# A change to a kernel

A Trainium2 kernel in Tile. Each change is traced through the code before it is run; then its result is given, and at the end why.

## The inputs

From the reference program:

~~~python
kernel_name = 'mk_seq_preln_d1_jaxref_r4_3f6865'
~~~

The reference program's inputs, by name, type and shape:

~~~text
L0_attn_x: float32 [8, 1024, 256]
L0_attn_Wq: float32 [256, 256]
L0_attn_bq: float32 [256]
L0_attn_Wk: float32 [256, 256]
L0_attn_bk: float32 [256]
L0_attn_Wv: float32 [256, 256]
L0_attn_bv: float32 [256]
L0_attn_Wo: float32 [256, 256]
L0_attn_bo: float32 [256]
L0_attn_dp_w1: float32 [256, 128]
L0_attn_dp_b1: float32 [128]
L0_attn_ln_g: float32 [128]
L0_attn_ln_b: float32 [128]
L0_attn_dp_w2: float32 [128, 1]
L0_attn_dp_b2: float32 [1]
L0_attn_g_w1: float32 [1, 16]
L0_attn_g_b1: float32 [16]
L0_attn_g_w2: float32 [16, 1]
L0_attn_g_b2: float32 [1]
L0_ffn_gate_w: float32 [8, 256]
L0_ffn_gate_bias: float32 [8]
L0_ffn_w1: float32 [8, 128, 256]
L0_ffn_w2: float32 [8, 256, 128]
L0_ffn_w3: float32 [8, 128, 256]
L0_ffn_shared_gate_w: float32 [256, 256]
L0_ffn_shared_up_w: float32 [256, 256]
L0_ffn_shared_down_w: float32 [256, 256]
~~~

## The kernel

This version passes the check below. Parts that the changes do not touch are left out, as marked.

~~~python
from collections import deque
from contextlib import ExitStack
import concourse.bass as bass
import concourse.tile as tile
from concourse import mybir
from concourse._compat import with_exitstack
from concourse.masks import make_identity
F32 = mybir.dt.float32
F32R = mybir.dt.float32r
BF16 = mybir.dt.bfloat16
I32 = mybir.dt.int32
AF = mybir.ActivationFunctionType
ALU = mybir.AluOpType
AX = mybir.AxisListType
# ... lines 15 to 21 stand in the diff
NG, HG, HP = 4, 4, 32
NT = S // P
KC = E // P
H1 = 128
GH = 16
NE, FF, SH = 8, 128, 256
# ... lines 28 to 39 stand in the diff
NP3 = 3
# ... lines 41 to 46 stand in the diff
for _n, _k in _VEC:
    VEC[_n] = (NVEC, NVEC + _k)
    NVEC += _k
@with_exitstack
def layer_kernel(ctx: ExitStack, tc: tile.TileContext, x, wqk, bqk, wvh, wo, vec,
                 gate_w, we, out):
    nc = tc.nc
    const = ctx.enter_context(tc.tile_pool(name="const", bufs=1))
    stat = ctx.enter_context(tc.tile_pool(name="stat", bufs=2))
    dram = ctx.enter_context(tc.tile_pool(name="dram", bufs=1, space=DRAM))
    ident = const.tile([P, P], F32, name="ident")
    make_identity(nc, ident)
    nhalf = const.tile([P, NT], F32, name="nhalf")
    nc.gpsimd.memset(nhalf, -0.5)
    before = const.tile([P, NE, NE], F32, name="before")
    nc.gpsimd.memset(before, 1.0)
    nc.gpsimd.affine_select(out=before, in_=before, pattern=[[1, NE], [-1, NE]],
                            compare_op=ALU.is_gt, fill=0.0, base=0, channel_multiplier=0)
    def rows(ap):
        return ap.rearrange("(c p) m -> p c m", p=P)
    def half(ap, m):
        b, hf = divmod(m, 2)
        return ap[b, hf * HB : (hf + 1) * HB, :].rearrange("(t p) e -> p t e", p=P)
    vec_sb = const.tile([P, NVEC], F32, name="vec_sb")
    nc.scalar.dma_start(vec_sb, vec.partition_broadcast(P))
    def par(name):
        a, z = VEC[name]
        return vec_sb[:, a:z]
    def moments(src, n, name, tag, pool):
        st = stat.tile([P, n, 6], F32, name=f"st_{name}", tag="st")
        mv = stat.tile([P, n, 2], F32, name=f"mv_{name}", tag="mv")
        for t in range(n):
            nc.vector.bn_stats(st[:, t, :], src[:, t, :])
        for t in range(n):
            nc.vector.bn_aggr(mv[:, t, :], st[:, t, :])
        ss = pool.tile([P, 2, n], F32, name=f"ss_{name}", tag=tag)
        nc.vector.tensor_scalar(ss[:, 0], mv[:, :, 1], EPS, None, ALU.add)
        nc.gpsimd.tensor_tensor(ss[:, 0], ss[:, 0], nhalf[:, :n], ALU.pow)
        nc.vector.scalar_tensor_tensor(ss[:, 1], mv[:, :, 0], -1.0, ss[:, 0], ALU.mult, ALU.mult)
        return ss
    def normed(dst, src, ss, t):
        nc.scalar.activation(dst, src, AF.Identity, bias=ss[:, 1, t : t + 1], scale=ss[:, 0, t : t + 1])
    def layer_norm(src, dst, n, name):
        ss = moments(src, n, name, "ss", stat)
        for t in range(n):
            normed(dst[:, t, :], src[:, t, :], ss, t)
    def three(ps, w, x, n=KC):
        k = 0
        for c in range(n):
            (wh, wl), (xh, xl) = w(c), x(c)
            for a, v in ((wh, xh), (wh, xl), (wl, xh)):
                nc.tensor.matmul(ps, lhsT=a, rhs=v, start=(k == 0), stop=(k == 3 * n - 1))
                k += 1
    def cut(ps, pool, shape, name, tag):
        hi = pool.tile(shape, F32R, name=f"{name}_h", tag=f"{tag}_h")
        lo = pool.tile(shape, F32R, name=f"{name}_l", tag=f"{tag}_l")
# ... lines 103 to 120 stand in the diff
    nc.gpsimd.memset(maskw, 0.0)
    nc.gpsimd.affine_select(out=maskw, in_=maskw, pattern=[[-1, HB]], compare_op=ALU.is_ge,
                            fill=MASKED, base=HB - P, channel_multiplier=1)
    def split_weights(src, n, m, name):
        raw = exq.tile([P, n, m], F32, name=f"raw_{name}", tag="ex")
        nc.scalar.dma_start(raw, src)
        hi = acon.tile([P, n, m], F32R, name=f"hi_{name}")
        lo = acon.tile([P, n, m], F32R, name=f"lo_{name}")
        nc.scalar.copy(hi, raw)
        nc.gpsimd.tensor_tensor(lo, raw, hi.bitcast(F32), ALU.subtract)
        return hi, lo
    wqk_s = split_weights(rows(wqk), KC, 2 * E, "wqk")
    bqk_sb = acon.tile([P, 4], F32, name="bqk_sb")
    nc.scalar.dma_start(bqk_sb, bqk)
# ... lines 135 to 169 stand in the diff
    for q, k in zip(qst, kst):
        nc.vector.memset(q[KQ:], 0.0)
        nc.gpsimd.memset(k[KQ:], 1.0)
    vs = [acon.tile([P, NT, NH, DH + 1], F32, name=f"v{n}") for n in range(2)]
    for v in vs:
# ... lines 175 to 181 stand in the diff
        dr = stat.tile([P, NT], F32, name=f"dr_{b}", tag="dr")
        for hf in range(2):
            xb = one.tile([P, 4, E], F32, name=f"x_{b}_{hf}", tag="x")
            nc.sync.dma_start(xb, half(x, 2 * b + hf))
            yield
            layer_norm(xb, xb, 4, f"x{b}_{hf}")
            yield
            xh = one.tile([P, KC, HB], F32R, name=f"xh_{b}_{hf}", tag="xh")
            xl = one.tile([P, KC, HB], F32R, name=f"xl_{b}_{hf}", tag="xl")
            for c in range(KC):
                pt = ps_ms.tile([P, HB], F32, name=f"pt_{b}_{hf}_{c}", tag="ms")
                for t in range(4):
                    nc.tensor.transpose(pt[:, t * P : (t + 1) * P], xb[:, t, c * P : (c + 1) * P], ident)
                nc.scalar.copy(xh[:, c, :], pt)
                nc.vector.tensor_tensor(xl[:, c, :], pt, xh[:, c, :].bitcast(F32), ALU.subtract)
                yield
            for j in (2, 0, 3, 1):
                col = slice(j * P, (j + 1) * P)
                pp = ps_ms.tile([P, HB], F32, name=f"pp_{b}_{hf}_{j}", tag="ms")
                three(pp, lambda c: (wqk_s[0][:, c, col], wqk_s[1][:, c, col]),
                      lambda c: (xh[:, c, :], xl[:, c, :]), KC)
                pr = two.tile([P, NP3, HB], BF16, name=f"pr_{b}_{hf}_{j}", tag="pr")
                rest = one.tile([P, HB], F32, name=f"rest_{b}_{hf}_{j}", tag="rest")
                bias = bqk_sb[:, j : j + 1]
                nc.scalar.activation(pr[:, 0, :], pp, AF.Identity, bias=bias)
                nc.vector.scalar_tensor_tensor(rest, pp, bias, pr[:, 0, :], ALU.add, ALU.subtract)
                nc.scalar.copy(pr[:, 1, :], rest)
                nc.gpsimd.tensor_tensor(pr[:, 2, :], rest, pr[:, 1, :], ALU.subtract)
# ... lines 210 to 215 left out
                pv = ps_ms.tile([P, E + H1], F32, name=f"pv_{b}_{n}", tag="ms")
# ... lines 217 to 223 left out
            def wide(name):
# ... lines 225 to 234 left out
        def small(name):
            return par(name).unsqueeze(1).broadcast_to([P, NT, GH])
# ... lines 237 to 243 left out
        nc.scalar.activation(gate, gate, AF.Tanh, bias=par("g_b2"))
# ... lines 245 to 252 left out
    def load(b, g):
        qs, ks = stacks(b, g)
        r = slice((g % 2) * HG * DH, (g % 2 + 1) * HG * DH)
        for dst, part, j in ((ks, KPART, 2 + g // 2), (qs, QPART, g // 2)):
            src = parts_of[b][j][r].rearrange("(i d) k s -> d k i s", d=DH)
            for n, k in enumerate(part):
                nc.scalar.dma_start(dst[n * DH : (n + 1) * DH], src[:, k])
    def maxima(b, g):
# ... lines 261 to 263 left out
        for t in range(NT):
# ... lines 265 to 274 left out
            for i in range(HG):
# ... lines 276 to 280 left out
                if (t % 4, i) == (3, HG - 1):
                    hf = t // 4
                    shift(b, g, hf, mx[:, :, 4 * hf : 4 * hf + 4], m2[:, :, 4 * hf : 4 * hf + 4])
                yield
    def shift(b, g, hf, mx, m2):
        qs, _ = stacks(b, g)
# ... lines 287 to 295 left out
        pt = ps_ms.tile([P, P], BF16, name=f"mt_{b}_{g}_{hf}", tag="ms")
# ... lines 297 to 302 left out
    def exponentials(b, g, qh, t, nxt):
# ... lines 304 to 306 left out
        ex = exq.tile([P, HG, HB], F32, name=f"ex_{b}_{g}_{qh}_{t}", tag="ex")
        for i in range(HG):
            sc = ps_ex.tile([P, HB], F32, name=f"sk_{b}_{g}_{qh}_{t}_{i}", tag="ex")
# ... lines 310 to 313 left out
        if c0 == t * P:
            nc.gpsimd.affine_select(out=ex[:, :, :P], in_=ex[:, :, :P], pattern=[[0, HG], [1, P]],
                                    compare_op=ALU.is_ge, fill=0.0, base=0, channel_multiplier=-1)
# ... lines 317 to 322 left out
    def normalise(b, g, qh):
# ... lines 324 to 326 left out
        if g == 0:
            o_of[b, qh] = one.tile([P, 4, NH, DH], F32, name=f"o_{b}_{qh}", tag=f"o{qh}")
        o = o_of[b, qh]
        pn = ps_ms.tile([P, 4, HG, HP], F32, name=f"pn_{b}_{g}_{qh}", tag="ms")
        for t in range(4):
            nc.tensor.transpose(pn[:, t], avs[:, t * P : (t + 1) * P], ident)
        rec = two.tile([P, 4, HG, 1], F32, name=f"rec_{b}_{g}_{qh}", tag="rec")
        nc.vector.reciprocal(rec, pn[:, :, :, 0:1])
        for t in range(4):
            nc.vector.tensor_tensor(o[:, t, g * HG : (g + 1) * HG, :], pn[:, t, :, 1 : DH + 1],
                                    rec[:, t].broadcast_to([P, HG, DH]), ALU.mult)
        yield
    def project(b):
        ss_of[b] = []
        for hf in range(2):
            xr = one.tile([P, 4, E], F32, name=f"xr_{b}_{hf}", tag="xr")
            nc.sync.dma_start(xr, half(x, 2 * b + hf))
            nc.gpsimd.tensor_tensor(xr, xr, par("bo").unsqueeze(1).broadcast_to([P, 4, E]), ALU.add)
            oT = one.tile([P, KC, HB], F32, name=f"oT_{b}_{hf}", tag="oT")
            o = o_of[b, hf].rearrange("p t h d -> p t (h d)")
            for c in range(KC):
                pt = ps_ms.tile([P, HB], F32, name=f"po_{b}_{hf}_{c}", tag="ms")
                for t in range(4):
                    nc.tensor.transpose(pt[:, t * P : (t + 1) * P], o[:, t, c * P : (c + 1) * P], ident)
                nc.scalar.copy(oT[:, c, :], pt)
            yield
            for t2 in range(2):
                po = ps_ms.tile([P, 2, E], F32, name=f"pw_{b}_{hf}_{t2}", tag="ms")
                for t in range(2):
                    tok = slice((2 * t2 + t) * P, (2 * t2 + t + 1) * P)
                    for c in range(KC):
                        nc.tensor.matmul(po[:, t, :], lhsT=oT[:, c, tok], rhs=wo_sb[:, c, :],
                                         start=(c == 0), stop=(c == KC - 1))
# ... lines 360 to 574 stand in the diff
    class Background:
        def __init__(self):
            self.queue = deque()
            self.pending = 0.0
        def add(self, gen, rate, first=False):
            (self.queue.appendleft if first else self.queue.append)((gen, rate))
        def step(self):
            if not self.queue:
                self.pending = 0.0
                return
            self.pending += self.queue[0][1]
            while self.pending >= 1 and self.queue:
                self.pending -= 1
                self.piece()
        def piece(self):
            try:
                next(self.queue[0][0])
            except StopIteration:
                self.queue.popleft()
# ... lines 594 to 600 stand in the diff
    load(0, 0)
    load(0, 1)
    run(maxima(0, 0))
    for k, (b, g) in enumerate(units):
        if g == 0 and b + 1 < B:
            far.add(prologue(b + 1), PROLOGUE_RATE)
        nxt = maxima(*units[k + 1]) if k + 1 < len(units) else iter(())
        late = deque()
        def weigh_next():
            qh, t, ex = late.popleft()
            weigh(b, g, qh, t, ex)
            if t == ORDER[qh][-1]:
                gen = normalise(b, g, qh)
                next(gen)
                near.add(gen, 1, True)
        for n, (qh, t) in enumerate(STEPS):
            late.append((qh, t, exponentials(b, g, qh, t, nxt)))
            if len(late) > LAG:
# ... lines 619 to 625 stand in the diff
                load(*units[k + 2])
        while late:
            weigh_next()
        run(nxt)
# ... lines 630 to 636 stand in the diff
    from concourse.bass_utils import run_bass_kernel_spmd
    def attn(name):
        return np.asarray(inputs["L0_attn_" + name])
    def ffn(name):
        return np.asarray(inputs["L0_ffn_" + name])
    vec = {k: (ffn(k) if k == "gate_bias" else attn(k)).reshape(-1) for k, _ in _VEC}
    w1, w3 = (np.concatenate([ffn(r), ffn("shared_" + s).reshape(-1, FF, E)]) for r, s in (("w1", "gate_w"), ("w3", "up_w")))
    w2 = np.concatenate([ffn("w2"), ffn("shared_down_w").reshape(E, -1, FF).transpose(1, 0, 2)])
    w13 = np.concatenate([w1.transpose(0, 2, 1), w3.transpose(0, 2, 1)], axis=2)
    arrays = {
        "x": attn("x"),
        "wqk": np.concatenate([attn("Wq"), attn("Wk")], axis=1),
        "bqk": np.concatenate([attn("bq"), attn("bk")]).reshape(4, P).T,
        "wvh": np.concatenate([attn("Wv"), attn("dp_w1")], axis=1),
        "wo": attn("Wo"),
        "vec": np.concatenate([vec[k] for k, _ in _VEC]),
        "gate_w": ffn("gate_w").T,
        "we": np.concatenate([w13.reshape(NX, KC, P, 2 * FF).transpose(0, 2, 1, 3).reshape(NX, P, KC * 2 * FF),
                              w2.transpose(0, 2, 1)], axis=2),
# ... lines 656 to 658 left out
    for name, a in arrays.items():
        a = np.ascontiguousarray(a)
        feed[f"in_{name}"] = a
        args.append(nc.dram_tensor(f"in_{name}", a.shape, mybir.dt.from_np(a.dtype), kind="ExternalInput").ap())
    args.append(nc.dram_tensor("out", (B, S, E), F32, kind="ExternalOutput").ap())
# ... lines 664 to 667 left out
~~~

## The check

Each version is built for the chip and then run in the instruction-level simulator with its race detector on. The run must end, and the outputs must be finite and agree with the reference within bounds. A version can fail by a data race, a semaphore race, a deadlock, NaN or inf, wrong values, a read of memory that it has not written, or a refusal by the build. The simulator fills memory that was never written with NaN and refuses most reads of bytes that still belong to an earlier tile. Tile gives a tile its slot at its first write; tiles of one tag take their slots in the order in which the code first writes them, while other ready work may be reordered; a deadlock over slots is found when the kernel is built.

## Change 1, to the kernel above

~~~diff
--- before.py
+++ after.py
@@ -15,7 +15,6 @@
 PSUM = bass.MemoryType.PSUM
 DRAM = bass.MemoryType.DRAM
 P = 128
-LOG_P = 7
 HB = 512
 B, S, E = 8, 1024, 256
 NH, DH = 16, 16
@@ -28,12 +27,13 @@
 EPS = 1e-5
 DATA = mybir.DependencyInfo(mybir.DependencyClass.Sync, mybir.DependencyReason.DATA)
 NX = NE + SH // FF
-SETTLE = 10
+GROUPS = ((0, 1, 2, 3), (4, 5), (6, 7))
+LOG_BS = 8
+BS = 1 << LOG_BS
+LOADS = 4
 LAG = 2
 PROLOGUE_RATE = 1.0
-FFN_RATE = 2.5
 WE = KC * 2 * FF + E
-NBLK = ((2 * S + NE * (P - 1)) // P + 1) // 2 * 2
 ORDER = ((0, 1, 2, 3), (4, 0, 5, 1, 6, 2, 7, 3))
 MASKED = -1e30
 LOWEST = -3e38
@@ -41,6 +41,8 @@
 QPART = (0, 0, 0, 1, 1, 2)
 KPART = (0, 1, 2, 0, 1, 0)
 KQ = len(QPART) * DH
+def nblk(g):
+    return (2 * S * len(GROUPS[g]) + NE * (BS - 1)) // BS
 _VEC = [("dp_b1", H1), ("ln_g", H1), ("ln_b", H1), ("dp_w2", H1), ("g_w1", GH), ("g_b1", GH),
         ("g_w2", GH), ("bo", E), ("bv", E), ("gate_bias", NE), ("dp_b2", 1), ("g_b2", 1)]
 VEC, NVEC = {}, 0
@@ -103,18 +105,20 @@
         nc.scalar.copy(hi, ps)
         nc.vector.tensor_tensor(lo, ps, hi.bitcast(F32), ALU.subtract)
         return hi, lo
-    acon = ctx.enter_context(tc.tile_pool(name="acon", bufs=1))
-    two = ctx.enter_context(tc.tile_pool(name="two", bufs=2))
-    exq = ctx.enter_context(tc.tile_pool(name="exq", bufs=3))
-    one = ctx.enter_context(tc.tile_pool(name="one", bufs=1))
-    fw = ctx.enter_context(tc.tile_pool(name="fw", bufs=2))
-    fx = ctx.enter_context(tc.tile_pool(name="fx", bufs=1))
-    fwt = ctx.enter_context(tc.tile_pool(name="fwt", bufs=3))
-    adr = ctx.enter_context(tc.tile_pool(name="adr", bufs=2, space=DRAM))
-    ps_ex = ctx.enter_context(tc.tile_pool(name="ps_ex", bufs=2, space=PSUM))
-    ps_mx = ctx.enter_context(tc.tile_pool(name="ps_mx", bufs=3, space=PSUM))
-    ps_av = ctx.enter_context(tc.tile_pool(name="ps_av", bufs=1, space=PSUM))
-    ps_ms = ctx.enter_context(tc.tile_pool(name="ps_ms", bufs=2, space=PSUM))
+    x1s = [dram.tile([NT, P, E], F32, name=f"x1_{b}") for b in range(B)]
+    xn_d = [dram.tile([nblk(g) * BS, E], F32, name=f"xn_d{g}") for g in range(len(GROUPS))]
+    y_d = [dram.tile([nblk(g) * BS, E], F32, name=f"y_d{g}") for g in range(len(GROUPS))]
+    ss_of = {}
+    att = ExitStack()
+    acon = att.enter_context(tc.tile_pool(name="acon", bufs=1))
+    two = att.enter_context(tc.tile_pool(name="two", bufs=2))
+    exq = att.enter_context(tc.tile_pool(name="exq", bufs=3))
+    one = att.enter_context(tc.tile_pool(name="one", bufs=1))
+    adr = att.enter_context(tc.tile_pool(name="adr", bufs=2, space=DRAM))
+    ps_ex = att.enter_context(tc.tile_pool(name="ps_ex", bufs=2, space=PSUM))
+    ps_mx = att.enter_context(tc.tile_pool(name="ps_mx", bufs=3, space=PSUM))
+    ps_av = att.enter_context(tc.tile_pool(name="ps_av", bufs=1, space=PSUM))
+    ps_ms = att.enter_context(tc.tile_pool(name="ps_ms", bufs=2, space=PSUM))
     ident_b = acon.tile([P, P], BF16, name="ident_b")
     make_identity(nc, ident_b)
     maskw = acon.tile([P, HB], BF16, name="maskw")
@@ -135,35 +139,6 @@
     wvh_s = split_weights(rows(wvh), KC, E + H1, "wvh")
     wo_sb = acon.tile([P, KC, E], F32, name="wo_sb")
     nc.scalar.dma_start(wo_sb, rows(wo))
-    gw_s = split_weights(rows(gate_w), KC, NE, "gw")
-    wtab = dram.tile([NX * P, 2, WE], F32, name="wtab")
-    for e in range(NX):
-        raw = exq.tile([P, WE], F32, name=f"raw_e{e}", tag="ex")
-        nc.scalar.dma_start(raw, we[e])
-        nc.gpsimd.tensor_scalar(raw[:, KC * 2 * FF :], raw[:, KC * 2 * FF :], 0.5, None, ALU.mult)
-        wt = fwt.tile([P, 2, WE], F32R, name=f"wt_e{e}", tag="wt")
-        nc.scalar.copy(wt[:, 0], raw)
-        nc.gpsimd.tensor_tensor(wt[:, 1], raw, wt[:, 0].bitcast(F32), ALU.subtract)
-        nc.scalar.dma_start(wtab[e * P : (e + 1) * P], wt.bitcast(F32))
-    earlier = acon.tile([P, P], BF16, name="earlier")
-    nc.gpsimd.memset(earlier, 1.0)
-    nc.gpsimd.affine_select(out=earlier, in_=earlier, pattern=[[1, P]], compare_op=ALU.is_gt, fill=0.0,
-                            base=0, channel_multiplier=-1)
-    ones = acon.tile([P, P], BF16, name="ones")
-    nc.gpsimd.memset(ones, 1.0)
-    starts = acon.tile([1, NBLK], F32, name="starts")
-    for j in range(NBLK):
-        nc.gpsimd.memset(starts[:, j : j + 1], float(j * P))
-    x1s = [dram.tile([NT, P, E], F32, name=f"x1_{b}") for b in range(B)]
-    xn_s = [dram.tile([NT, P, E], F32, name=f"xn_{b}") for b in range(B)]
-    xn_d = [dram.tile([NBLK * P, E], F32, name=f"xn_d{n}") for n in range(2)]
-    y_d = [dram.tile([NBLK * P, E], F32, name=f"y_d{n}") for n in range(2)]
-    zero = exq.tile([P, HG * HB], F32, name="zero", tag="ex")
-    nc.gpsimd.memset(zero, 0.0)
-    for d in xn_d:
-        for j in range(0, NBLK, 8):
-            n = min(8, NBLK - j)
-            nc.scalar.dma_start(d[j * P : (j + n) * P].rearrange("(p j) e -> p (j e)", p=P), zero[:, : n * E])
     NS = 3
     qst = [acon.tile([P, HG, S], BF16, name=f"qst{n}") for n in range(NS)]
     kst = [acon.tile([P, HG, S], BF16, name=f"kst{n}") for n in range(NS)]
@@ -175,7 +150,7 @@
         nc.gpsimd.memset(v[:, :, :, 0:1], 1.0)
     av = ps_av.tile([P, HB], F32, name="av")
     nc.vector.memset(av, 0.0)
-    parts_of, o_of, ss_of = {}, {}, {}
+    parts_of, o_of = {}, {}
     def prologue(b):
         parts_of[b] = [adr.tile([P, NP3, S], BF16, name=f"pd_{b}_{j}", tag=f"pd{j}") for j in range(4)]
         v = vs[b % 2]
@@ -360,215 +335,8 @@
                 nc.vector.tensor_tensor(xr[:, 2 * t2 : 2 * t2 + 2, :], xr[:, 2 * t2 : 2 * t2 + 2, :], po, ALU.add)
                 yield
             nc.sync.dma_start(x1s[b][4 * hf : 4 * hf + 4].rearrange("t p e -> p t e"), xr)
-            ss_of[b].append(moments(xr, 4, f"y{b}_{hf}", f"ssy{hf}", fw))
-            yield
-        ffn.add(shared(b), FFN_RATE)
-    def pair(tag, name):
-        return fw.tile([P, 2, E], F32, name=f"{tag}_{name}", tag=tag)
-    def turned(src, n, name, tag):
-        pt = ps_ms.tile([P, n, P], F32, name=f"pt_{name}", tag="ms")
-        for c in range(n):
-            nc.tensor.transpose(pt[:, c, :], src[:, c * P : (c + 1) * P], ident)
-        return cut(pt, fx if tag == "xt" else fw, [P, n, P], name, tag)
-    def hidden(xts, wts, name):
-        pg = ps_ms.tile([P, 2, 2, FF], F32, name=f"pg_{name}", tag="ms")
-        for k, (xt, wt) in enumerate(zip(xts, wts)):
-            w13 = wt[:, :, : KC * 2 * FF].rearrange("p k (c m) -> p k c m", c=KC)
-            three(pg[:, k], lambda c: (xt[0][:, c], xt[1][:, c]), lambda c: (w13[:, 0, c], w13[:, 1, c]))
-        th = fw.tile([P, 2, FF], F32, name=f"th_{name}", tag="th")
-        nc.scalar.activation(th, pg[:, :, 0], AF.Tanh, scale=0.5)
-        hd = fw.tile([P, 2, FF], F32, name=f"hd_{name}", tag="hd")
-        nc.vector.scalar_tensor_tensor(hd, th, 1.0, pg[:, :, 0], ALU.add, ALU.mult)
-        nc.vector.tensor_tensor(hd, hd, pg[:, :, 1], ALU.mult)
-        yield
-        return turned(hd.rearrange("p k m -> p (k m)"), 2, f"h{name}", "ht")
-    def expert(at, name):
-        wt = fwt.tile([P, 2, WE], F32R, name=f"wt_{name}", tag="wt")
-        nc.sync.dma_start(wt.bitcast(F32), wtab[at])
-        return wt
-    def chunked(xt, k):
-        return tuple(part[:, KC * k : KC * (k + 1)] for part in xt)
-    def two_tiles(ap, n):
-        return ap[n : n + 2].rearrange("t p e -> p t e")
-    def shared(b):
-        sig = fw.tile([P, NT, NE], F32, name=f"sig_{b}", tag="sig")
-        wts = [expert(slice((NE + k) * P, (NE + k + 1) * P), f"s{b}_{k}") for k in range(NX - NE)]
-        for n in range(0, NT, 2):
-            name = f"s{b}_{n}"
-            xr = pair("xr", name)
-            nc.sync.dma_start(xr, two_tiles(x1s[b], n))
-            yield
-            xn = pair("xn", name)
-            for t in range(2):
-                normed(xn[:, t], xr[:, t], ss_of[b][n // 4], n % 4 + t)
-            xt = turned(xn.rearrange("p t e -> p (t e)"), 2 * KC, f"x{name}", "xt")
-            yield
-            nc.sync.dma_start(two_tiles(xn_s[b], n), xn)
-            pl = ps_ms.tile([P, 2, NE], F32, name=f"pl_{name}", tag="ms")
-            for t in range(2):
-                three(pl[:, t], lambda c: (xt[0][:, KC * t + c], xt[1][:, KC * t + c]), lambda c: (gw_s[0][:, c], gw_s[1][:, c]))
-            nc.scalar.activation(sig[:, n : n + 2, :], pl, AF.Exp, scale=-1.0)
-            yield
-            hts = []
-            for t in range(2):
-                hts.append((yield from hidden([chunked(xt, t)] * 2, wts, f"{name}_{t}")))
-                yield
-            py = ps_ms.tile([P, 2, E], F32, name=f"py_{name}", tag="ms")
-            for t in range(2):
-                three(py[:, t], lambda c: (hts[t][0][:, c], hts[t][1][:, c]),
-                      lambda c: (wts[c][:, 0, KC * 2 * FF :], wts[c][:, 1, KC * 2 * FF :]), NX - NE)
-            nc.vector.tensor_tensor(xr, xr, py, ALU.add)
-            yield
-            nc.sync.dma_start(two_tiles(x1s[b], n), xr)
-        yield from routed(b, sig)
-    def top2(val, n, name):
-        full = [P, NT, n, n]
-        other, own = val.unsqueeze(2).broadcast_to(full), val.unsqueeze(3).broadcast_to(full)
-        ahead = one.tile(full, BF16, name=f"ahead_{name}", tag=f"ahead{n}")
-        equal = one.tile(full, BF16, name=f"equal_{name}", tag=f"equal{n}")
-        nc.vector.tensor_tensor(ahead, other, own, ALU.is_gt)
-        nc.vector.tensor_tensor(equal, other, own, ALU.is_equal)
-        nc.vector.tensor_tensor(equal, equal, before[:, :n, :n].unsqueeze(1).broadcast_to(full), ALU.mult)
-        nc.vector.tensor_tensor(ahead, ahead, equal, ALU.add)
-        rank = one.tile([P, NT, n], F32, name=f"rank_{name}", tag=f"rank{n}")
-        nc.vector.tensor_reduce(rank, ahead, AX.X, ALU.add)
-        nc.vector.tensor_scalar(rank, rank, 2.0, None, ALU.is_lt)
-        return rank
-    def running(src, shape, axis, name):
-        sh = 1
-        while sh < shape[axis]:
-            dst = one.tile(shape, F32, name=f"run_{name}_{sh}", tag=f"run{axis}_{sh}")
-            at = lambda a, z: tuple(slice(a, z) if k == axis else slice(None) for k in range(len(shape)))
-            nc.vector.tensor_copy(dst[at(0, sh)], src[at(0, sh)])
-            nc.vector.tensor_tensor(dst[at(sh, None)], src[at(sh, None)], src[at(0, shape[axis] - sh)], ALU.add)
-            src, sh = dst, 2 * sh
-        return src
-    def routed(b, s):
-        sh3 = [P, NT, NE]
-        def small(tag, shape=sh3, dtype=F32):
-            return one.tile(shape, dtype, name=f"{tag}_{b}", tag=f"r_{tag}")
-        nc.vector.tensor_scalar(s, s, 1.0, None, ALU.add)
-        nc.vector.reciprocal(s, s)
-        sc = small("sc")
-        nc.vector.tensor_tensor(sc, s, par("gate_bias").unsqueeze(1).broadcast_to(sh3), ALU.add)
-        duo = sc.rearrange("p t (g k) -> p t g k", k=2)
-        grp = small("grp", [P, NT, NE // 2])
-        nc.vector.tensor_tensor(grp, duo[:, :, :, 0], duo[:, :, :, 1], ALU.add)
-        gsel = top2(grp, NE // 2, f"g{b}")
-        yield
-        nc.vector.tensor_tensor(duo, duo, gsel.unsqueeze(3).broadcast_to([P, NT, NE // 2, 2]), ALU.mult)
-        sel = top2(sc, NE, f"e{b}")
-        yield
-        ew = small("ew")
-        nc.vector.tensor_tensor(ew, s, sel, ALU.mult)
-        den = small("den", [P, NT])
-        nc.vector.tensor_reduce(den, ew, AX.X, ALU.add)
-        nc.vector.tensor_scalar(den, den, 1e-20, None, ALU.add)
-        nc.vector.reciprocal(den, den)
-        nc.vector.tensor_tensor(ew, ew, den.unsqueeze(2).broadcast_to(sh3), ALU.mult)
-        nc.vector.tensor_scalar(ew, ew, 2.5, None, ALU.mult)
-        selb = small("selb", dtype=BF16)
-        nc.vector.tensor_copy(selb, sel)
-        pc = ps_ms.tile([P, 2, NT, NE], F32, name=f"pc_{b}", tag="ms")
-        nc.tensor.matmul(pc[:, 0], lhsT=earlier, rhs=selb, start=True, stop=True)
-        nc.tensor.matmul(pc[:, 1], lhsT=ones, rhs=selb, start=True, stop=True)
-        cnt = small("cnt")
-        nc.vector.tensor_copy(cnt, pc[:, 1])
-        slot = small("slot")
-        nc.vector.tensor_tensor(slot, pc[:, 0], cnt, ALU.subtract)
-        yield
-        total = running(cnt, sh3, 1, f"t{b}")
-        nc.vector.tensor_tensor(slot, slot, total, ALU.add)
-        pad = small("pad", [P, NE])
-        whole = small("whole", [P, NE], I32)
-        nc.vector.tensor_scalar(whole, total[:, NT - 1, :], P - 1.0, None, ALU.add)
-        nc.vector.tensor_scalar(whole, whole, LOG_P, LOG_P, ALU.arith_shift_right, ALU.arith_shift_left)
-        nc.vector.tensor_copy(pad, whole)
-        ends = running(pad, [P, NE], 1, f"e{b}")
-        nc.vector.tensor_tensor(pad, ends, pad, ALU.subtract)
-        nc.vector.tensor_tensor(slot, slot, pad.unsqueeze(1).broadcast_to(sh3), ALU.add)
-        nc.vector.scalar_tensor_tensor(slot, slot, 1.0, sel, ALU.add, ALU.mult)
-        at = small("at", [P, 2, NT])
-        nc.vector.tensor_reduce(at[:, 0], slot, AX.X, ALU.max)
-        nc.vector.tensor_reduce(at[:, 1], slot, AX.X, ALU.add)
-        nc.vector.tensor_tensor(at[:, 1], at[:, 1], at[:, 0], ALU.subtract)
-        yield
-        wt2 = fw.tile([P, 2, NT], F32, name=f"wt2_{b}", tag="wt2")
-        nc.vector.tensor_tensor(slot, slot, at[:, 0].unsqueeze(2).broadcast_to(sh3), ALU.is_equal)
-        nc.vector.tensor_tensor(slot, slot, ew, ALU.mult)
-        nc.vector.tensor_reduce(wt2[:, 0], slot, AX.X, ALU.add)
-        nc.vector.tensor_tensor(ew, ew, slot, ALU.subtract)
-        nc.vector.tensor_reduce(wt2[:, 1], ew, AX.X, ALU.add)
-        ix = fw.tile([P, 2, NT], I32, name=f"ix_{b}", tag="ix")
-        nc.vector.tensor_scalar(ix, at, 1.0, None, ALU.subtract)
-        past = small("past", [1, NBLK, NE])
-        nc.vector.tensor_tensor(past, starts.unsqueeze(2).broadcast_to([1, NBLK, NE]),
-                                ends[0:1].unsqueeze(1).broadcast_to([1, NBLK, NE]), ALU.is_ge)
-        be = small("be", [1, NBLK])
-        nc.vector.tensor_reduce(be, past, AX.X, ALU.add)
-        bi = fw.tile([1, NBLK], I32, name=f"bi_{b}", tag="bi")
-        nc.vector.tensor_scalar(bi, be, NE - 1.0, float(P), ALU.min, ALU.mult)
-        yield
-        xd, yd = xn_d[b % 2], y_d[b % 2]
-        scattered = []
-        for n in range(0, NT, 2):
-            xn = pair("xn", f"t{b}_{n}")
-            nc.sync.dma_start(xn, two_tiles(xn_s[b], n))
-            yield
-            for t in range(2):
-                for k in range(2):
-                    to = bass.IndirectOffsetOnAxis(ap=ix[:, k, n + t : n + t + 1], axis=0)
-                    ins = nc.gpsimd.indirect_dma_start(out=xd, out_offset=to, in_=xn[:, t], in_offset=None).ins
-                    for other in scattered:
-                        tc.declare_no_dep(ins, other, reason="slots differ")
-                    scattered.append(ins)
-                yield
-        for _ in range(SETTLE):
-            yield
-        def fetch(j):
-            wts = []
-            for n in range(j, j + 2):
-                at_row = nc.sync.value_load(bi[0:1, n : n + 1], min_val=0, max_val=(NE - 1) * P)
-                wts.append(expert(bass.ds(at_row, P), f"r{b}_{n}"))
-            xg = pair("xn", f"r{b}_{j}")
-            ins = nc.sync.dma_start(xg, xd[j * P : (j + 2) * P].rearrange("(t p) e -> p t e", p=P)).ins
-            for other in scattered[:-1]:
-                tc.add_manual_dep(ins, other.name, DATA, reason="reads what it scattered")
-            return wts, xg
-        ready = fetch(0)
-        for j in range(0, NBLK, 2):
-            name = f"r{b}_{j}"
-            wts, xg = ready
-            xt = turned(xg.rearrange("p t e -> p (t e)"), 2 * KC, f"x{name}", "xt")
-            yield
-            ht = yield from hidden([chunked(xt, k) for k in range(2)], wts, name)
-            yield
-            py = ps_ms.tile([P, 2, E], F32, name=f"py_{name}", tag="ms")
-            for k, wt in enumerate(wts):
-                three(py[:, k], lambda c: (ht[0][:, k], ht[1][:, k]),
-                      lambda c: (wt[:, 0, KC * 2 * FF :], wt[:, 1, KC * 2 * FF :]), 1)
-            yb = pair("yb", name)
-            nc.scalar.copy(yb, py)
-            if j + 2 < NBLK:
-                ready = fetch(j + 2)
-            yield
-            nc.sync.dma_start(yd[j * P : (j + 2) * P].rearrange("(t p) e -> p t e", p=P), yb)
-        for _ in range(SETTLE):
-            yield
-        for n in range(0, NT, 2):
-            acc = pair("xr", f"a{b}_{n}")
-            nc.sync.dma_start(acc, two_tiles(x1s[b], n))
-            for t in range(2):
-                yg = pair("yb", f"g{b}_{n}_{t}")
-                for k in range(2):
-                    at_slot = bass.IndirectOffsetOnAxis(ap=ix[:, k, n + t : n + t + 1], axis=0)
-                    nc.gpsimd.indirect_dma_start(out=yg[:, k], out_offset=None, in_=yd, in_offset=at_slot)
-                yield
-                for k in range(2):
-                    nc.vector.scalar_tensor_tensor(acc[:, t], yg[:, k], wt2[:, k, n + t : n + t + 1], acc[:, t],
-                                                   ALU.mult, ALU.add)
-            yield
-            nc.sync.dma_start(out[b, n * P : (n + 2) * P, :].rearrange("(t p) e -> p t e", p=P), acc)
+            ss_of[b].append(moments(xr, 4, f"y{b}_{hf}", f"ssy{b}_{hf}", const))
+            yield
     def run(gen):
         for _ in gen:
             pass
@@ -594,7 +362,7 @@
         def finish(self):
             while self.queue:
                 self.piece()
-    near, far, ffn = Background(), Background(), Background()
+    near, far = Background(), Background()
     STEPS = [(qh, t) for qh in range(2) for t in ORDER[qh]]
     units = [(b, g) for b in range(B) for g in range(NG)]
     run(prologue(0))
@@ -619,7 +387,6 @@
                 weigh_next()
             near.step()
             far.step()
-            ffn.step()
             if n == 8 and k + 2 < len(units):
                 if g == 2:
                     far.finish()
@@ -630,7 +397,317 @@
         if g == NG - 1:
             near.add(project(b), 1)
     near.finish()
-    ffn.finish()
+    att.close()
+    ffn_ctx = ctx.enter_context(ExitStack())
+    fcon = ffn_ctx.enter_context(tc.tile_pool(name="fcon", bufs=1))
+    grp = ffn_ctx.enter_context(tc.tile_pool(name="grp", bufs=2))
+    rt = ffn_ctx.enter_context(tc.tile_pool(name="rt", bufs=1))
+    fx = ffn_ctx.enter_context(tc.tile_pool(name="fx", bufs=6))
+    fn = ffn_ctx.enter_context(tc.tile_pool(name="fn", bufs=22))
+    fw = ffn_ctx.enter_context(tc.tile_pool(name="fw", bufs=3))
+    ps_x = ffn_ctx.enter_context(tc.tile_pool(name="ps_x", bufs=2, space=PSUM))
+    ps_g = ffn_ctx.enter_context(tc.tile_pool(name="ps_g", bufs=2, space=PSUM))
+    ps_h = ffn_ctx.enter_context(tc.tile_pool(name="ps_h", bufs=2, space=PSUM))
+    ps_y = ffn_ctx.enter_context(tc.tile_pool(name="ps_y", bufs=2, space=PSUM))
+    earlier = fcon.tile([P, P], BF16, name="earlier")
+    nc.gpsimd.memset(earlier, 1.0)
+    nc.gpsimd.affine_select(out=earlier, in_=earlier, pattern=[[1, P]], compare_op=ALU.is_gt, fill=0.0,
+                            base=0, channel_multiplier=-1)
+    ones = fcon.tile([P, P], BF16, name="ones")
+    nc.gpsimd.memset(ones, 1.0)
+    most = max(nblk(g) for g in range(len(GROUPS)))
+    starts = fcon.tile([1, most], F32, name="starts")
+    for j in range(most):
+        nc.gpsimd.memset(starts[:, j : j + 1], float(j * BS))
+    w_hi = fcon.tile([P, NX * WE], F32R, name="w_hi")
+    w_lo = fcon.tile([P, NX * WE], F32R, name="w_lo")
+    def split(hi, lo, src, shape, name):
+        raw = fw.tile(shape, F32, name=f"raw_{name}", tag="raw")
+        nc.sync.dma_start(raw, src)
+        nc.scalar.copy(hi, raw)
+        nc.vector.tensor_tensor(lo, raw, hi.bitcast(F32), ALU.subtract)
+    gw = [fcon.tile([P, KC, NE], F32R, name=f"gw_{k}") for k in range(2)]
+    split(*gw, rows(gate_w), [P, KC, NE], "gw")
+    for e in (*range(NE, NX), *range(NE)):
+        at = slice(e * WE, (e + 1) * WE)
+        split(w_hi[:, at], w_lo[:, at], we[e], [P, WE], f"e{e}")
+    w_s = [w[:, NE * WE :].rearrange("p (k w) -> p k w", k=NX - NE) for w in (w_hi, w_lo)]
+    def pair(tag, name, pool=fw):
+        return pool.tile([P, 2, E], F32, name=f"{tag}_{name}", tag=tag)
+    def two_tiles(ap, n):
+        return ap[n : n + 2].rearrange("t p e -> p t e")
+    def turned(pool, src, n, name, tag):
+        pt = pool.tile([P, n, P], F32, name=f"pt_{name}", tag=tag)
+        for c in range(n):
+            nc.tensor.transpose(pt[:, c, :], src[:, c * P : (c + 1) * P], ident)
+        return cut(pt, fw, [P, n, P], name, tag)
+    def turn_x(xn, name):
+        return turned(ps_x, xn.rearrange("p t e -> p (t e)"), 2 * KC, f"x{name}", "xt")
+    def silu(pg, name):
+        th = fw.tile([P, 2, FF], F32, name=f"th_{name}", tag="th")
+        nc.scalar.activation(th, pg[:, :, 0], AF.Tanh, scale=0.5)
+        hd = fw.tile([P, 2, FF], F32, name=f"hd_{name}", tag="hd")
+        nc.vector.scalar_tensor_tensor(hd, th, 1.0, pg[:, :, 0], ALU.add, ALU.mult)
+        nc.vector.tensor_tensor(hd, hd, pg[:, :, 1], ALU.mult)
+        return hd
+    def turn_h(hd, name):
+        return turned(ps_h, hd.rearrange("p k m -> p (k m)"), 2, f"h{name}", "ht")
+    def at(parts, *ix):
+        return tuple(p[(slice(None), *ix)] for p in parts)
+    class Shared:
+        def __init__(self, g, b, n, xn, sig):
+            self.b, self.n, self.name, self.xn, self.sig = b, n, f"s{b}_{n}", xn, sig
+            self.xr = pair("xr", self.name)
+            nc.sync.dma_start(self.xr, two_tiles(x1s[b], n))
+        def first(self):
+            for t in range(2):
+                normed(self.xn[:, t], self.xr[:, t], ss_of[self.b][self.n // 4], self.n % 4 + t)
+            self.xt = turn_x(self.xn, self.name)
+        def second(self):
+            pl = ps_y.tile([P, 2, NE], F32, name=f"pl_{self.name}", tag="y")
+            for t in range(2):
+                three(pl[:, t], lambda c: at(self.xt, KC * t + c), lambda c: at(gw, c))
+            nc.scalar.activation(self.sig, pl, AF.Exp, scale=-1.0)
+            self.hd = []
+            for t in range(2):
+                name = f"{self.name}_{t}"
+                pg = ps_g.tile([P, 2, 2, FF], F32, name=f"pg_{name}", tag="g")
+                three(pg, lambda c: at(self.xt, KC * t + c),
+                      lambda c: at(w_s, slice(None), slice(c * 2 * FF, (c + 1) * 2 * FF)))
+                self.hd.append(silu(pg, name))
+        def third(self):
+            self.ht = [turn_h(hd, f"{self.name}_{t}") for t, hd in enumerate(self.hd)]
+        def fourth(self):
+            py = ps_y.tile([P, 2, E], F32, name=f"py_{self.name}", tag="y")
+            for t in range(2):
+                three(py[:, t], lambda c: at(self.ht[t], c), lambda c: at(w_s, c, slice(KC * 2 * FF, None)), NX - NE)
+            nc.vector.tensor_tensor(self.xr, self.xr, py, ALU.add)
+            nc.sync.dma_start(two_tiles(x1s[self.b], self.n), self.xr)
+    class Block:
+        def __init__(self, g, j, scattered, expert):
+            self.g, self.name, self.expert = g, f"r{g}_{j}", expert
+            self.span = slice(j * BS, (j + 1) * BS)
+            self.xg = pair("xg", self.name)
+            ins = nc.sync.dma_start(self.xg, self.slots(xn_d[g])).ins
+            for other in scattered[:-1]:
+                tc.add_manual_dep(ins, other.name, DATA, reason="reads what it scattered")
+        def slots(self, ap):
+            return ap[self.span].rearrange("(t p) e -> p t e", p=P)
+        def weights(self, a, n):
+            col = bass.ds(self.expert() + a, n)
+            return w_hi[:, col], w_lo[:, col]
+        def first(self):
+            self.xt = turn_x(self.xg, self.name)
+        def second(self):
+            pg = ps_g.tile([P, 2, 2, FF], F32, name=f"pg_{self.name}", tag="g")
+            for t in range(2):
+                three(pg[:, t], lambda c: at(self.xt, KC * t + c), lambda c: self.weights(c * 2 * FF, 2 * FF))
+            self.hd = silu(pg, self.name)
+        def third(self):
+            self.ht = turn_h(self.hd, self.name)
+        def fourth(self):
+            py = ps_y.tile([P, 2, E], F32, name=f"py_{self.name}", tag="y")
+            for t in range(2):
+                three(py[:, t], lambda c: at(self.ht, t), lambda c: self.weights(KC * 2 * FF, E), 1)
+            yb = pair("yb", self.name)
+            nc.scalar.copy(yb, py)
+            nc.sync.dma_start(self.slots(y_d[self.g]), yb)
+    def top2(val, nt, n, name):
+        full = [P, nt, n, n]
+        other, own = val.unsqueeze(2).broadcast_to(full), val.unsqueeze(3).broadcast_to(full)
+        ahead = rt.tile(full, BF16, name=f"ahead_{name}", tag="ahead")
+        equal = rt.tile(full, BF16, name=f"equal_{name}", tag="equal")
+        nc.vector.tensor_tensor(ahead, other, own, ALU.is_gt)
+        yield
+        nc.vector.tensor_tensor(equal, other, own, ALU.is_equal)
+        yield
+        nc.vector.tensor_tensor(equal, equal, before[:, :n, :n].unsqueeze(1).broadcast_to(full), ALU.mult)
+        yield
+        nc.vector.tensor_tensor(ahead, ahead, equal, ALU.add)
+        yield
+        rank = rt.tile([P, nt, n], F32, name=f"rank_{name}", tag=f"rank{n}")
+        nc.vector.tensor_reduce(rank, ahead, AX.X, ALU.add)
+        nc.vector.tensor_scalar(rank, rank, 2.0, None, ALU.is_lt)
+        yield
+        return rank
+    def running(src, shape, axis, name):
+        sh = 1
+        while sh < shape[axis]:
+            dst = rt.tile(shape, F32, name=f"run_{name}_{sh}", tag=f"run{axis}{len(shape)}_{sh}")
+            part = lambda a, z: tuple(slice(a, z) if k == axis else slice(None) for k in range(len(shape)))
+            nc.vector.tensor_copy(dst[part(0, sh)], src[part(0, sh)])
+            nc.vector.tensor_tensor(dst[part(sh, None)], src[part(sh, None)], src[part(0, shape[axis] - sh)], ALU.add)
+            src, sh = dst, 2 * sh
+        return src
+    class Routing:
+        def __init__(self, g):
+            self.g, self.nt, self.nb = g, NT * len(GROUPS[g]), nblk(g)
+            self.sig = grp.tile([P, self.nt, NE], F32, name=f"sig_{g}", tag="sig")
+            self.xn, self.scattered, self.loaded, self.chosen = {}, [], {}, False
+        def choose(self):
+            g, nt, s = self.g, self.nt, self.sig
+            sh3 = [P, nt, NE]
+            def small(tag, shape=sh3, dtype=F32, pool=rt):
+                return pool.tile(shape, dtype, name=f"{tag}_{g}", tag=f"r_{tag}")
+            nc.vector.tensor_scalar(s, s, 1.0, None, ALU.add)
+            nc.vector.reciprocal(s, s)
+            yield
+            sc = small("sc")
+            nc.vector.tensor_tensor(sc, s, par("gate_bias").unsqueeze(1).broadcast_to(sh3), ALU.add)
+            duo = sc.rearrange("p t (g k) -> p t g k", k=2)
+            two_of = small("two", [P, nt, NE // 2])
+            nc.vector.tensor_tensor(two_of, duo[:, :, :, 0], duo[:, :, :, 1], ALU.add)
+            gsel = yield from top2(two_of, nt, NE // 2, f"g{g}")
+            nc.vector.tensor_tensor(duo, duo, gsel.unsqueeze(3).broadcast_to([P, nt, NE // 2, 2]), ALU.mult)
+            sel = yield from top2(sc, nt, NE, f"e{g}")
+            selb = small("selb", dtype=BF16)
+            nc.vector.tensor_copy(selb, sel)
+            pc = [ps_h.tile(sh3, F32, name=f"pc_{g}_{k}", tag="ht") for k in range(2)]
+            for p, w in zip(pc, (earlier, ones)):
+                nc.tensor.matmul(p, lhsT=w, rhs=selb, start=True, stop=True)
+            cnt, slot = small("cnt"), small("slot")
+            nc.vector.tensor_copy(cnt, pc[1])
+            nc.vector.tensor_tensor(slot, pc[0], cnt, ALU.subtract)
+            yield
+            total = running(cnt, sh3, 1, f"t{g}")
+            yield
+            nc.vector.tensor_tensor(slot, slot, total, ALU.add)
+            pad, whole = small("pad", [P, NE]), small("whole", [P, NE], I32)
+            nc.vector.tensor_scalar(whole, total[:, nt - 1, :], BS - 1.0, None, ALU.add)
+            nc.vector.tensor_scalar(whole, whole, LOG_BS, LOG_BS, ALU.arith_shift_right, ALU.arith_shift_left)
+            nc.vector.tensor_copy(pad, whole)
+            ends = running(pad, [P, NE], 1, f"e{g}")
+            nc.vector.tensor_tensor(pad, ends, pad, ALU.subtract)
+            nc.vector.tensor_tensor(slot, slot, pad.unsqueeze(1).broadcast_to(sh3), ALU.add)
+            nc.vector.scalar_tensor_tensor(slot, slot, 1.0, sel, ALU.add, ALU.mult)
+            both = small("both", [P, 2, nt])
+            nc.vector.tensor_reduce(both[:, 0], slot, AX.X, ALU.max)
+            nc.vector.tensor_reduce(both[:, 1], slot, AX.X, ALU.add)
+            nc.vector.tensor_tensor(both[:, 1], both[:, 1], both[:, 0], ALU.subtract)
+            self.ix = small("ix", [P, 2, nt], I32, grp)
+            nc.vector.tensor_scalar(self.ix, both, 1.0, None, ALU.subtract)
+            yield
+            for i in range(nt):
+                b, n = GROUPS[g][i // NT], i % NT
+                for k in range(2):
+                    ins = nc.gpsimd.indirect_dma_start(out=xn_d[g], out_offset=self.index(k, i),
+                                                       in_=self.xn[b, n // 2][:, n % 2], in_offset=None).ins
+                    for other in self.scattered:
+                        tc.declare_no_dep(ins, other, reason="slots differ")
+                    self.scattered.append(ins)
+            past = small("past", [1, self.nb, NE])
+            wide = [1, self.nb, NE]
+            nc.vector.tensor_tensor(past, starts[:, : self.nb].unsqueeze(2).broadcast_to(wide),
+                                    ends[0:1].unsqueeze(1).broadcast_to(wide), ALU.is_ge)
+            be = small("be", [1, self.nb])
+            nc.vector.tensor_reduce(be, past, AX.X, ALU.add)
+            self.bi = small("bi", [1, most], I32, grp)
+            nc.vector.tensor_scalar(self.bi[:, : self.nb], be, NE - 1.0, float(WE), ALU.min, ALU.mult)
+            yield
+            ew, den = small("ew"), small("den", [P, nt])
+            nc.vector.tensor_tensor(ew, s, sel, ALU.mult)
+            nc.vector.tensor_reduce(den, ew, AX.X, ALU.add)
+            nc.vector.tensor_scalar(den, den, 1e-20, None, ALU.add)
+            nc.vector.reciprocal(den, den)
+            yield
+            nc.vector.tensor_tensor(ew, ew, den.unsqueeze(2).broadcast_to(sh3), ALU.mult)
+            nc.vector.tensor_scalar(ew, ew, 2.5, None, ALU.mult)
+            self.wt2 = small("wt2", [P, 2, nt], pool=grp)
+            nc.vector.tensor_tensor(slot, slot, both[:, 0].unsqueeze(2).broadcast_to(sh3), ALU.is_equal)
+            nc.vector.tensor_tensor(slot, slot, ew, ALU.mult)
+            nc.vector.tensor_reduce(self.wt2[:, 0], slot, AX.X, ALU.add)
+            nc.vector.tensor_tensor(ew, ew, slot, ALU.subtract)
+            nc.vector.tensor_reduce(self.wt2[:, 1], ew, AX.X, ALU.add)
+            self.chosen = True
+            yield
+        def index(self, k, i):
+            return bass.IndirectOffsetOnAxis(ap=self.ix[:, k, i : i + 1], axis=0)
+        def expert(self, j):
+            if j not in self.loaded:
+                n = min(LOADS, self.nb - j)
+                _, vals = nc.values_load_multi_w_load_instructions(
+                    self.bi[0:1, j : j + n], engines=(mybir.EngineType.PE,), min_val=0, max_val=(NE - 1) * WE)
+                self.loaded.update(zip(range(j, j + n), vals))
+            return self.loaded[j]
+        def combine(self):
+            g, held = self.g, deque()
+            def add():
+                i, acc, ygs = held.popleft()
+                b, n = GROUPS[g][i // NT], i % NT
+                for t, yg in enumerate(ygs):
+                    for k in range(2):
+                        nc.vector.scalar_tensor_tensor(acc[:, t], yg[:, k], self.wt2[:, k, i + t : i + t + 1], acc[:, t],
+                                                       ALU.mult, ALU.add)
+                nc.sync.dma_start(out[b, n * P : (n + 2) * P, :].rearrange("(t p) e -> p t e", p=P), acc)
+            for i in range(0, self.nt, 2):
+                acc = pair("acc", f"a{g}_{i}")
+                nc.sync.dma_start(acc, two_tiles(x1s[GROUPS[g][i // NT]], i % NT))
+                ygs = []
+                for t in range(2):
+                    yg = pair("yg", f"g{g}_{i}_{t}", fx)
+                    for k in range(2):
+                        nc.gpsimd.indirect_dma_start(out=yg[:, k], out_offset=None, in_=y_d[g],
+                                                     in_offset=self.index(k, i + t))
+                    ygs.append(yg)
+                    yield
+                held.append((i, acc, ygs))
+                if len(held) > 1:
+                    add()
+                    yield
+            while held:
+                add()
+                yield
+    back = deque()
+    pipe = deque()
+    FETCH = 2
+    def behind():
+        while back:
+            try:
+                next(back[0])
+                return
+            except StopIteration:
+                back.popleft()
+    def advance():
+        for item in list(pipe):
+            if item[1]:
+                item[1].popleft()()
+        while pipe and not pipe[0][1]:
+            pipe.popleft()
+    def push(item):
+        pipe.append((item, deque((item.first, item.second, item.third, item.fourth))))
+        advance()
+    routings = [Routing(g) for g in range(len(GROUPS))]
+    def shared_items(g):
+        r = routings[g]
+        for i in range(0, r.nt, 2):
+            b, n = GROUPS[g][i // NT], i % NT
+            xn = r.xn[b, n // 2] = pair("xn", f"n{b}_{n}", fn)
+            yield Shared(g, b, n, xn, r.sig[:, i : i + 2, :])
+    def block_items(g):
+        r = routings[g]
+        for j in range(r.nb):
+            yield Block(g, j, r.scattered, lambda j=j: r.expert(j))
+    def flush():
+        while pipe:
+            advance()
+            behind()
+    for g in range(len(GROUPS)):
+        for item in shared_items(g):
+            push(item)
+            for _ in range(4):
+                behind()
+        advance()
+        back.append(routings[g].choose())
+    for g in range(len(GROUPS)):
+        while not routings[g].chosen:
+            behind()
+        for item in block_items(g):
+            push(item)
+            behind()
+        flush()
+        back.append(routings[g].combine())
+    while back:
+        behind()
 def kernel(**inputs):
     import numpy as np
     import concourse.bacc as bacc
~~~

### Trace

1. The diff, hunk by hunk.
 - Constants: LOG_P, SETTLE, FFN_RATE and NBLK go. GROUPS, BS=256, LOADS=4 and `nblk(g)` come.
 - Pools: attention pools move into `att`; fw, fx, fwt move or go. `x1s`, `xn_d` and `y_d` are DRAM tiles, one `xn_d`/`y_d` per group.
 - Setup: `wtab`, `earlier`, `ones`, `starts`, `xn_s` and the `zero` tile with its DMAs into `xn_d` are removed.
 - `project`: moments go to pool `const`, tags `ssy{b}_{hf}`.
 - The old background FFN functions go, and so does `ffn.step()`.
 - Tail: `att.close()`, new SBUF pools, four PSUM pools of two, resident weights `w_hi`/`w_lo`, and the classes Shared, Block and Routing in a four-stage pipe.

2. PSUM. After `att.close()`, `ps_x`, `ps_g`, `ps_h` and `ps_y` each have one tag and two buffers. `pt` for x is 4\*128\*4 = 2048 bytes, `pg` is 2\*2\*128\*4 = 2048, `py` is 2\*256\*4 = 2048, and the rest are smaller. Eight banks exactly. The two `start=True` groups in one `pg` or `py` run one after the other on columns of their own; the second clears bits, not data, as the Trainium skill's PSUM page says, and the first is complete by then. Closed.

3. SBUF in bytes per partition.
 - `fcon`: w_hi and w_lo, 10\*768\*4 = 30720 each; earlier and ones 512, starts 160, gw 128: 62240.
 - `fw`: raw 3072, xt 4096, ht 2048, th and hd 2048, xr, xg, yb, acc 8192: 19456\*3 = 58368.
 - `fn`: 22\*2048 = 45056. `fx`: 6\*2048 = 12288.
 - `grp`: (1024+256+160+256)\*2 = 3392.
 - `rt`: ahead and equal 8192, ranks 1536, runs 5216, remaining tags 6976: 21920.
 - `const`: 512+32+256+4352+512 = 5664. `stat`: about 384 printed.
 The printed total is 209312 against about 208 KiB. It fits by about 3,500; any `stat` tags in left-out lines are not known.

4. Slots of `fn`. Group 0 holds 16 `xn` tiles and group 1 adds 8, so tiles 23 and 24 need slots of tiles 1 and 2. Are the scatters of group 0 traced by then? `choose(0)` yields once, then five times in each `top2`, then after `slot`, `total` and `ix`: 14 yields. Its 15th step emits all scatters. Each group 1 item gives four steps, so step 15 falls in item 4; tile 23 is first written at item 7. Group 2 takes slots that group 0 has released. Closed.

5. Slots of `grp`, two buffers for three groups. `sig_2` is first written in group 2's items, and `sig_0` is last read in step 16 of `choose(0)`, earlier. `ix_2` is harder: `choose(2)` runs behind the blocks of group 0, while `combine(0)` still reads `ix_0` and is traced later. Does a cycle arise? `ix_2` waits for `combine(0)`, which waits for `y_d[0]`, which waits for group 0's blocks. Those use `bi_0`, `xn_d[0]`, the weights and pipe tags; none of them needs `ix_2`. `choose(2)` finishes its `pc` tiles before `ix_2`, so no `ht` bank is held by the blocked write. `wt2_2` likewise waits only for `combine(0)`. Unready work may be passed by ready work, so no cycle shows.

6. Resident weights. Experts NE..NX-1 then 0..7 are split, and all ten column spans of `w_hi` and `w_lo` are written. The index is min(be,7)\*768, and `expert()+a+n` reaches at most 5376+512+256 = 6144, inside 7680. `bi` is written on `[: self.nb]`; `expert` reads n = min(4, nb-j) values, and for nb=39 the last load is 36..38. In bounds. The registers are loaded on PE, where the matmuls use them.

7. Moved reads of moments. `ss_of[b]` now lives in `const`, with sixteen separate tags, written during `project` and still present after `att.close()`. `near.finish()` drains every `project` before the tail, so `x1s` is all written too. Closed.

8. Sizes of the routed buffers. `nblk(0)` = (2\*1024\*4 + 8\*255)//256 = 10232//256 = 39, thus 9984 rows. For groups 1 and 2: (4096+2040)//256 = 23, thus 5888 rows. The worst padded sum is a multiple of 256 no larger than 10232, hence 39 blocks, so scatter indices stay in range.

9. Who writes all rows of `xn_d[g]` before they are read? Scatter count for group 0: nt = 32 token tiles, two choices, 128 rows: 8192 rows with distinct slots. 9984-8192 = 1792 rows get nothing. For groups 1 and 2: 4096 of 5888, so another 1792 rows each. The removed lines `nc.gpsimd.memset(zero, 0.0)` and `nc.scalar.dma_start(d[j * P : (j + n) * P]..., zero[:, : n * E])` were the only other writers. In the tail `xn_d` appears only as scatter target and in `self.slots(xn_d[g])`.

10. Are those rows read? `block_items` yields every j in `range(r.nb)`, and `Block.__init__` loads all 256 rows with `nc.sync.dma_start(self.xg, self.slots(xn_d[g]))`. The first block holding padding is the last block of some expert whose count is no multiple of 256, and even with perfect multiples the final blocks are empty. So on every routing the loads into `xg` take in 1792 rows of group 0 that are unwritten, that is, NaN. Block 38 is read whatever the data.

11. What follows in the engines? `turn_x` transposes `xg` through PE, then `cut` copies and subtracts, and `three` multiplies: if no check stopped it earlier, NaN would reach `xt`, `pg`, `th`, `hd`, `py`, `yb` and `y_d`. Padding slots are not gathered by `combine`, since `ix` names occupied slots only. If the transpose is formed as a product with `ident`, a NaN row also meets zeros and spreads to real tokens of the same 128-row tile. The Trainium skill's TensorE page writes it as `in.T @ identity`, which does not settle NaN handling. Either way NaN is present on the way.

12. Ordering of the scatter and the loads: the load carries manual deps on `scattered[:-1]`, and the tracked dependency covers the last scatter. `scattered` is filled before `chosen` is true, and blocks start only after that. No race is seen.

13. Weighing. Space fits narrowly, slots close, and indices stay in bounds. The one certain fault is the loss of the zero fill: the loads take in 1792 never-written rows per group, under every schedule. Because such bytes are NaN, the forecast is a non-finite value met on the way in the routed blocks. The remaining chance of a pass rests on padding staying out of the gathered rows.

Verdict before the run: it produces NaN or inf (chance of passing: 17 in 100).

### Result

The version produced NaN or inf.

~~~text
NonfiniteError: xn_d0_83 has 27136 nan elements, 41.40625%
~~~

## Trying a fix

Steps 9 and 10 found it: 27136 NaN are 106 rows of 256 in one 65536-element block of xn_d0, never scattered to. The fill must return for every group. The change also dropped the factor 0.5 on `w2`, absent from `silu` and `split`.

~~~diff
--- before.py
+++ after.py
@@ -140,4 +140,10 @@
     wo_sb = acon.tile([P, KC, E], F32, name="wo_sb")
     nc.scalar.dma_start(wo_sb, rows(wo))
+    zero = exq.tile([P, HG * HB], F32, name="zero", tag="ex")
+    nc.gpsimd.memset(zero, 0.0)
+    for g, d in enumerate(xn_d):
+        for j in range(0, nblk(g) * BS // P, 8):
+            n = min(8, nblk(g) * BS // P - j)
+            nc.scalar.dma_start(d[j * P : (j + n) * P].rearrange("(p j) e -> p (j e)", p=P), zero[:, : n * E])
     NS = 3
     qst = [acon.tile([P, HG, S], BF16, name=f"qst{n}") for n in range(NS)]
@@ -449,5 +455,5 @@
         hd = fw.tile([P, 2, FF], F32, name=f"hd_{name}", tag="hd")
         nc.vector.scalar_tensor_tensor(hd, th, 1.0, pg[:, :, 0], ALU.add, ALU.mult)
-        nc.vector.tensor_tensor(hd, hd, pg[:, :, 1], ALU.mult)
+        nc.vector.scalar_tensor_tensor(hd, hd, 0.5, pg[:, :, 1], ALU.mult, ALU.mult)
         return hd
     def turn_h(hd, name):
~~~

The fill covers 78, 46 and 46 pieces of 128 rows, so every row is written before the scatters and loads. It borrows an `exq` slot, adding no space. `(th + 1) * pg` is twice the SiLU, and 0.5 in `silu` restores its scale for shared and routed experts exactly. The remaining risk is another value fault or race in the new tail, hidden by the NaN stop. Chance of passing: 84 in 100.

The patched version passed the check.

The run confirms that the two hunks together pass; neither was tested alone, and the patched version was not run on a chip. The fill cures the missing writes. The 0.5 in `silu` mends the doubling that the code shows, for shared and routed experts alike; halving the `w2` columns in `split` would serve too. The fill DMAs stand in the setup again, on the scalar queue.

## Why change 1 failed

The rule that decides the first fault is the stated one of the check: the simulator fills memory that was never written with NaN. Before the change, the setup loop over `xn_d` had written zeros to both buffers, so a padding row held a finite value when a block was loaded whole.

The second fault has a rule of arithmetic. `silu` takes the tanh of half the gate, adds 1 and multiplies by the gate, which is twice the SiLU, so 0.5 must stand once between there and the output. Before the change it was applied to the `w2` columns in the loop that filled `wtab`, and that loop went with the table.

Harm from the missing fill on a chip depends on what the unwritten rows hold. `combine` gathers no padding slot, so finite stale rows do nothing. A stale NaN or inf could reach real tokens of the same 128-row tile if the transpose is a true product with `ident`, the form `in.T @ identity` that the Trainium skill's TensorE page gives; no run shown tests this. The doubled result does not depend on what memory holds.

The trace in hindsight. The forecast was right. Steps 9 and 10 decided it, and they hold.

Step 13 is false: "The one certain fault is the loss of the zero fill". The code shows a second: the removed setup scaled the `w2` columns by 0.5, while `silu` still computes (tanh(g/2)+1)\*g\*u, twice the wanted value, so the outputs of shared and routed experts are doubled. The failing run stopped before any output was compared, so no run shows the doubling by itself.

The build went through, which settles the doubts over space in step 3 and slots in steps 4 and 5. Step 3 left unseen `stat` tags open; step 5 leaned on reordering by the builder. The spread of NaN in step 11 was not shown: the check stopped at a block's rows of `xn_d0`.

To carry over. When setup code is removed from a kernel that scatters rows into padded blocks and reads whole blocks back, recount the rows scattered against the rows read, and follow every constant applied in the removed loop, such as a 0.5 folded into weights, to its new place.
